# A change to a kernel

A Trainium2 kernel in raw Bass. Each change is traced through the code before it is run; then its result is given, and at the end why.

## The inputs

From the reference program:

~~~python
kernel_name = 'mk_adj_resnorm_d4_adj_r2_419e8f'
~~~

The reference program's inputs, by name, type and shape:

~~~text
x: float32 [64, 128, 256]
adj: float32 [64, 128, 128]
nodemask: bool [64, 128]
L0_gnn_W_qkv: float32 [256, 1536]
L0_gnn_W_out: float32 [512, 256]
L0_gnn_b_out: float32 [256]
L1_gnn_W1: float32 [512, 256]
L1_gnn_b1: float32 [512]
L1_gnn_gamma: float32 [512]
L1_gnn_beta: float32 [512]
L1_gnn_W2: float32 [256, 512]
L1_gnn_b2: float32 [256]
L2_gnn_Wv: float32 [256, 256]
L2_gnn_bv: float32 [256]
L2_gnn_aw: float32 [512, 1]
L2_gnn_ab: float32 [1]
L2_gnn_Wk: float32 [3, 256, 256]
L2_gnn_bk: float32 [3, 256]
L3_gnn_W: float32 [256, 512]
~~~

## The kernel

This version passes the check below. Parts that the changes do not touch are left out, as marked.

~~~python
from contextlib import ExitStack
import concourse.bass as bass
from concourse import mybir
F32 = mybir.dt.float32
F32R = mybir.dt.float32r
BF16 = mybir.dt.bfloat16
U8 = mybir.dt.uint8
ALU = mybir.AluOpType
ACT = mybir.ActivationFunctionType
AX_X = mybir.AxisListType.X
AX_XY = mybir.AxisListType.XY
P = 128
HEADS = 8
DH = 64
# ... lines 15 to 19 left out
SLOPE = 0.2
BIG = float(2.0 ** 100)
def gnn_stack_kernel(nc, x, adj, nodemask, W_qkv, W_out, b_out, W1, b1, gamma, beta, W2, b2,
                     Wv, bv, aw, ab, Wk, bk, W3, out):
    NG, N, D = x.shape
    G = 2
# ... lines 26 to 36 left out
    with ctx:
# ... lines 38 to 41 left out
        def at(name, shape, dt=F32, keep=True):
            size = 1
            for n in shape[1:]:
                size *= n
            size *= {F32: 4, F32R: 4, BF16: 2, U8: 1}[dt]
            t = nc.alloc_sbuf_tensor_at(name, shape, dt, offset=place[0])
            place[0] += (size + 31) // 32 * 32
            assert place[0] <= arena_base + free - 32, (name, place[0])
            return t
# ... lines 51 to 68 left out
        gate_c = at("gate_c", [P, 1])
        mask_ab = at("mask_ab", [P, 4])
# ... lines 71 to 75 left out
        mrow_l = at("mrow_l", [P, G, P], BF16)
        mrow_r = at("mrow_r", [P, G, P], BF16)
        xin = at("xin", [P, G, D])
        adj_in = at("adj_in", [P, G, P])
        mask_bc8 = at("mask_bc8", [P, G * P], U8)
        work_base = place[0]
        adjT = at("adjT", [P, G, P])
        adjTb = at("adjTb", [P, G, P])
        gate = at("gate", [P, G, P])
        gT = pair("gT", [P, G, P])
        aT = pair("aT", [P, G, P])
        HT = at("HT", [P, G, P])
        BHT = at("BHT", [P, G, P])
        DHn = at("DHn", [P, G, P])
        DHT = at("DHT", [P, G, P])
        AT = at("AT", [P, G, P])
        mbc = at("mbc", [P, G * P])
# ... lines 93 to 98 left out
        osb = at("osb", [P, HEADS, DH])
        oT = pair("oT", [P, G, IC, P])
        ys0 = at("ys0", [P, G, D])
        ysb = at("ysb", [P, G, D])
        x1 = at("x1", [P, G, D])
        x2 = at("x2", [P, G, D])
# ... lines 105 to 110 stand in the diff
        z01 = at("z01", [P, G, 2, D])
        e1 = at("e1", [P, G, P])
        e2 = at("e2", [P, G, P])
# ... lines 114 to 132 left out
        sj = at("sj", [P, G, 2])
# ... lines 134 to 165 left out
        PS = ctx.enter_context(nc.psum_tensor("PS", [P, 8, 512], F32))
        bA, bB, bD, bC, bE, bP, bQ, bR = range(8)
        def sem(name):
            return ctx.enter_context(nc.semaphore(name))
        ld_wqkv, ld_wout, ld_w1, ld_w2, ld_w3, ld_wk, ld_vec, ld_mask, ld_gb = (
            sem(n) for n in ("ld_wqkv", "ld_wout", "ld_w1", "ld_w2", "ld_w3", "ld_wk", "ld_vec", "ld_mask", "ld_gb"))
        ident_ok = sem("ident_ok")
        pool_const = sem("pool_const")
        set_flat = sem("set_flat")
        set_maskf = sem("set_maskf")
        set_beta = sem("set_beta")
        set_prod = sem("set_prod")
        set_wji = sem("set_wji")
        set_pe = sem("set_pe")
        set_copy = sem("set_copy")
        set_hi = sem("set_hi")
        set_lo = sem("set_lo")
        set_small = sem("set_small")
        x_in, a_in, m_in, y_out = (sem(n) for n in ("x_in", "a_in", "m_in", "y_out"))
# ... lines 185 to 204 stand in the diff
                                      "mv2", "xT3", "zb", "o3", "mv3", "hn", "x2", "x3"))
        (pool_resid1, pool_rsh, pool_rs1, pool_rs2, pool_aT, pool_z0, pool_out) = (
# ... lines 207 to 213 stand in the diff
            def done(self, ins):
                self.n += 1
                ins.then_inc(self.counter, 1)
                self.eng.wait_ge(self.counter, self.i * self.per_group + self.n)
# ... lines 218 to 239 left out
        splits.append((PS[:, bQ, :].rearrange("p (c d) -> p c d", c=DC), wvo[0][:, :, INNER:], wvo[1][:, :, INNER:],
# ... lines 241 to 250 left out
        def set_up_done(eng):
            eng.wait_ge(set_hi, N_SPLITS)
# ... lines 253 to 259 stand in the diff
        block = ctx.enter_context(nc.Block())
        @block.sync
        def _(sp):
            sp.dma_start(wqkv_raw[:].rearrange("p c h t d -> p c (h t d)"),
                         W_qkv.rearrange("(c p) n -> p c n", p=P)).then_inc(ld_wqkv, 16)
            sp.dma_start(w2_raw[:], W2.rearrange("(c p) n -> p c n", p=P)).then_inc(ld_w2, 16)
            sp.dma_start(w1_raw[:], W1.rearrange("(c p) n -> p c n", p=P)).then_inc(ld_w1, 16)
            sp.dma_start(wout_raw[:], W_out.rearrange("(c p) n -> p c n", p=P)).then_inc(ld_wout, 16)
            sp.dma_start(w3_raw[:], W3.rearrange("(c p) n -> p c n", p=P)).then_inc(ld_w3, 16)
            for k in range(3):
                sp.dma_start(wk_raw[:, k], Wk[k].rearrange("(c p) n -> p c n", p=P)).then_inc(ld_wk, 16)
            def load_group(i):
                sp.dma_start(adj_in[:], ag[:, bass.ds(i * G, G), :]).then_inc(a_in, 16)
                sp.dma_start(xin[:], xg[:, bass.ds(i * G, G), :]).then_inc(x_in, 16)
                sp.dma_start(mask_bc8[:], mask_rows[bass.ds(i, 1), :].rearrange("a n -> (a n)").partition_broadcast(P))\
                    .then_inc(m_in, 16)
            def used(i):
                sp.wait_ge(pe_adjT, i + 1)
                sp.wait_ge(pe_xT0, i + 1)
# ... lines 279 to 286 stand in the diff
            load_group(0)
            used(0)
            load_group(1)
            with sp.Fori(0, ITERS - 2) as j:
# ... lines 291 to 295 left out
            sp.wait_ge(y_out, 16 * ITERS)
        @block.tensor
        def _(pe):
# ... lines 299 to 305 left out
            def set_up():
# ... lines 307 to 344 left out
                pe.transpose(PS[:, bA, 0:NG], maskf[:], ident[0:NG, 0:NG]).then_inc(set_pe, 1)
# ... lines 346 to 361 left out
            def qk_(i, k):
                bank = (bC, bD)[k % 2]
                if k == 0:
                    pe.wait_ge(act_xT0, i + 1)
                    pe.wait_ge(dve_xT0, i + 1)
                    pe.wait_ge(dve_O, i * G)
                if k == 1:
                    pe.wait_ge(dve_y0, i * G)
                if k >= 2:
                    pe.wait_ge(act_qk, i * 4 + k - 1)
                for m in range(2 * k, 2 * k + 2):
                    t, h = m // 4, 2 * (m % 4)
                    for c in range(DC):
                        last = mm3(PS[:, bank, (m % 2) * G * P:(m % 2 + 1) * G * P],
                                   both(wqk, A, c, t, slice(h, h + 2)), both(xT0, A, c),
                                   start=(c == 0), stop=(c == DC - 1))
# ... lines 378 to 395 stand in the diff
                last.then_inc(pe_vo, 1)
            def DHT_(i):
                pe.wait_ge(dve_DH, i * G + G)
                for g in range(G):
                    last = pe.transpose(PS[:, bA, g * P:(g + 1) * P], DHn[:, g, :], ident[:])
                last.then_inc(pe_DHT, 1)
            def AT_(i):
                pe.wait_ge(act_DHT, i + 1)
                pe.wait_ge(pool_BHT, i * G + G)
                for g in range(G):
                    last = pe.matmul(PS[:, bA, g * P:(g + 1) * P], BHT[:, g, :], DHT[:, g, :], start=True, stop=True)
# ... lines 407 to 413 stand in the diff
                banks = ((bB, bD), (bC, bE))[t]
                for par in range(2):
                    p = par * DH
                    pe.matmul(PS[:, banks[par], :], mrow_l[p:p + DH, t, :],
                              mrow_r[p:p + DH, t:t + 1, :].to_broadcast([DH, HEADS // 2, P]),
                              start=True, stop=False, skip_group_check=True)
                for k in range(HEADS // 2):
                    for par in range(2):
                        p = par * DH
                        last = pe.matmul(PS[:, banks[par], k * P:(k + 1) * P], qk[p:p + DH, k, t, :],
                                         qk[p:p + DH, QKB // 2 + k, t, :], start=False,
                                         stop=(k == HEADS // 2 - 1), skip_group_check=True)
                last.then_inc(pe_S, 1)
# ... lines 427 to 442 left out
            def OT_(i, t, j):
                pe.wait_ge(dve_O, i * G + t + 1)
                if t == 0 and j is not None:
                    pe.wait_ge(act_Z2, j * G + 1)
                    pe.wait_ge(dve_Z2, j * G + 1)
                    pe.wait_ge(dve_sj, j * G + 1)
                for k in range(IC):
                    last = pe.transpose(PS[:, bQ, k * P:(k + 1) * P], osb[:, 2 * k:2 * k + 2, :], ident[:])
                last.then_inc(pe_OT, 1)
            def W_(i, t):
                pe.wait_ge(act_OT, i * G + t + 1)
                pe.wait_ge(dve_OT, i * G + t + 1)
                if t == 0:
                    pe.wait_ge(pool_gT, i + 1)
                dst = PS[:, (bB, bD)[t], 0:D]
                for k in range(IC):
# ... lines 459 to 470 stand in the diff
                pe.wait_ge(act_ax, j * G + g + 1)
                pe.wait_ge(dve_ax, j * G + g + 1)
                for c in range(DC):
                    last = mm3(PS[:, (bR, bP)[g], :], both(axT, A, g, c), both(w1t, A, c),
                               start=(c == 0), stop=(c == DC - 1))
# ... lines 476 to 481 stand in the diff
                last.then_inc(pe_hT, 1)
            def y1_(j, g):
                pe.wait_ge(act_hT, j * G + g + 1)
                pe.wait_ge(dve_hT, j * G + g + 1)
                for k in range(HC):
                    last = mm3(PS[:, (bP, bQ)[g], 0:D], both(hT, A, g, k), both(w2t, A, k),
                               start=(k == 0), stop=(k == HC - 1))
                last.then_inc(pe_y1, 1)
            def xT_(j, src, ready, done):
# ... lines 491 to 495 left out
                last.then_inc(done, 1)
            def Z_(j, g, i):
# ... lines 498 to 509 left out
                last.then_inc(pe_Z2, 1)
# ... lines 511 to 515 left out
            def T1_(j, g):
# ... lines 517 to 519 left out
                pe.wait_ge(dve_sj, j * G + G)
                pe.wait_ge(act_Z01, j * G + G)
                mm3(PS[:, (bA, bR)[g], 0:D + 2], both(alT, A, g), both(z2, A, g)).then_inc(pe_T1, 1)
            def T2_(j, g):
                pe.wait_ge(act_Y, j * G + g + 1)
                pe.wait_ge(dve_Yl, j * G + g + 1)
                mm3(PS[:, (bP, bA)[g], 0:D], both(alT, A, g), both(yT, A, g)).then_inc(pe_T2, 1)
            def Z3_(j, g):
                pe.wait_ge(act_xT3, j + 1)
                pe.wait_ge(dve_xT3, j + 1)
                for c in range(DC):
                    last = mm3(PS[:, (bP, bA)[g], :], both(xT2, A, c, g), both(w3t, A, c),
                               start=(c == 0), stop=(c == DC - 1))
                last.then_inc(pe_Z3, 1)
            def T3_(j, g):
                pe.wait_ge(pool_aT, j + 1)
                pe.wait_ge(act_za, j * G + g + 1)
                pe.wait_ge(act_zb, j * G + g + 1)
                pe.wait_ge(dve_zb, j * G + g + 1)
# ... lines 539 to 547 stand in the diff
                    h_(j, 0)
                    h_(j, 1)
                if F:
                    qk_(i, 3)
                    D_(i)
# ... lines 553 to 563 stand in the diff
                    y1_(j, 1)
                if F:
                    AT_(i)
# ... lines 567 to 576 left out
                    Z_(j, 1, i)
                    si_(j)
# ... lines 579 to 589 stand in the diff
                    T2_(j, 1)
                if F:
                    OT_(i, 1, j)
                    W_(i, 0)
                    W_(i, 1)
                if L:
# ... lines 596 to 599 left out
                if L:
                    qk_(n, 0)
                if B:
# ... lines 603 to 612 stand in the diff
            group(0, None, 1)
            group(1, 0, 2)
# ... lines 615 to 619 left out
        def _(act):
# ... lines 621 to 631 left out
            copy = ACT.Copy
            def set_up():
                def move(dst, src, n):
                    act.wait_ge(set_pe, n)
                    act.activation(dst, src, copy).then_inc(set_copy, 1)
# ... lines 637 to 639 left out
                for n, (src, hi, lo, factor, (ready, value)) in enumerate(splits):
                    act.wait_ge(ready, value)
                    if factor is None:
                        act.activation(hi, src, copy).then_inc(set_hi, 1)
                    else:
                        act.activation(hi, src, copy, scale=factor).then_inc(set_hi, 1)
                move(bw_bc[:], PS[:, bR, 0:D], SET_BW)
                move(mask33[:], PS[:, bA, 0:NG], SET_MASK)
            def adjT_(i):
                act.wait_ge(pe_adjT, i + 1)
                act.wait_ge(act_adjTb, i)
                act.activation(adjT[:].rearrange("p g n -> p (g n)"), PS[:, bA, 0:G * P], copy).then_inc(act_adjT, 1)
            def xT0_(i):
                act.wait_ge(pe_xT0, i + 1)
                act.activation(xT0[0][:].rearrange("p c g n -> p (c g n)"), PS[:, bB, :], copy).then_inc(act_xT0, 1)
            def gate_(i):
# ... lines 656 to 661 stand in the diff
            def carry(i):
                act.wait_ge(dve_al, i)
                act.wait_ge(pool_aT, i)
                act.activation(adjTb[:], adjT[:], copy).then_inc(act_adjTb, 1)
            def qk_(i, k):
                act.wait_ge(pe_qk, i * 4 + k + 1)
                act.activation(qk[:, 2 * k:2 * k + 2].rearrange("p m g n -> p (m g n)"),
                               PS[:, (bC, bD)[k % 2], :], copy).then_inc(act_qk, 1)
            def v_(i, g):
                bv_, bo_ = ((bB, bD), (bE, bC))[g]
                act.wait_ge(pe_v, i * G + g + 1)
                act.activation(vext[:, g, :, 0:DH], PS[:, bv_, :].rearrange("p (h d) -> p h d", h=HEADS), copy)\
# ... lines 674 to 676 left out
                act.activation(vo[0][:, g, :], PS[:, bo_, 0:D], copy, scale=m33[:, g:g + 1]).then_inc(act_vo, 1)
            def DHT_(i):
                act.wait_ge(pe_DHT, i + 1)
                act.activation(DHT[:].rearrange("p g n -> p (g n)"), PS[:, bA, 0:G * P], copy).then_inc(act_DHT, 1)
            def AT_(i):
                act.wait_ge(pe_AT, i + 1)
                act.activation(AT[:].rearrange("p g n -> p (g n)"), PS[:, bA, 0:G * P], copy).then_inc(act_AT, 1)
            def exp_(i, t):
                act.wait_ge(dve_sub, i * G + t + 1)
                act.activation(prob[:, t], prob[:, t], ACT.Exp, scale=SCALE).then_inc(act_exp, 1)
            def PT_(i, t):
                act.wait_ge(pe_PT, i * G + t + 1)
                act.activation(probT[:].rearrange("p (b k) n -> p b (k n)", b=2), PS[:, bB:bD + 1, :], copy)\
                    .then_inc(act_PT, 1)
            def OT_(i, t):
                act.wait_ge(pe_OT, i * G + t + 1)
                act.activation(oT[0][:, t].rearrange("p k n -> p (k n)"), PS[:, bQ, :], copy).then_inc(act_OT, 1)
# ... lines 694 to 706 stand in the diff
                act.activation(hid[:, g], hid[:, g], ACT.Relu).then_inc(act_relu, 1)
            def hT_(j, g):
                act.wait_ge(pe_hT, j * G + g + 1)
                act.activation(hT[0][:, g].rearrange("p k n -> p (k n)"), PS[:, (bQ, bR)[g], :], copy)\
                    .then_inc(act_hT, 1)
            def xT_(j, pe_done, done):
                act.wait_ge(pe_done, j + 1)
                act.activation(xT2[0][:].rearrange("p c g n -> p (c g n)"), PS[:, bR, :], copy).then_inc(done, 1)
            def Z_(j, g):
                act.wait_ge(pe_Z01, j * G + g + 1)
                act.activation(z01[:, g].rearrange("p t d -> p (t d)"), PS[:, (bP, bR)[g], :], copy)\
                    .then_inc(act_Z01, 1)
                act.wait_ge(pe_Z2, j * G + g + 1)
                act.activation(z2[0][:, g, 0:D], PS[:, (bQ, bA)[g], 0:D], copy).then_inc(act_Z2, 1)
            def E_(j, g):
                act.wait_ge(pe_si, j + 1)
                act.wait_ge(dve_sj, j * G + g + 1)
                src = PS[:, bP, g * P:(g + 1) * P]
                act.activation(e1[:, g], src, ACT.Exp, bias=sj[:, g, 0:1]).then_inc(act_E, 1)
                act.activation(e2[:, g], src, ACT.Exp, bias=sj[:, g, 1:2], scale=SLOPE).then_inc(act_E, 1)
            def Y_(j, g):
                act.wait_ge(dve_Y, j * G + g + 1)
                act.activation(yT[0][:, g], yv[:, g], copy).then_inc(act_Y, 1)
            def Z3_(j, g):
                act.wait_ge(pe_Z3, j * G + g + 1)
                act.activation(zb[0][:, g], PS[:, (bP, bA)[g], D:2 * D], copy).then_inc(act_zb, 1)
# ... lines 733 to 755 stand in the diff
                if F:
                    DHT_(i)
                if B:
# ... lines 759 to 766 stand in the diff
                    exp_(i, 0)
                if B:
# ... lines 769 to 783 left out
                if F:
                    OT_(i, 1)
                if L:
# ... lines 787 to 790 left out
                if L:
                    qk_(n, 0)
# ... lines 793 to 798 stand in the diff
            group(0, None, 1)
            group(1, 0, 2)
# ... lines 801 to 805 left out
        def _(dve):
            def f32(t):
                return t.bitcast(F32)
            def set_up():
# ... lines 810 to 813 left out
                dve.tensor_scalar(maskf[:], mask8[:], MIX, None, ALU.mult).then_inc(set_maskf, 1)
# ... lines 815 to 821 left out
                dve.tensor_reduce(wji[:], prod[:], AX_X, ALU.add).then_inc(set_wji, 1)
# ... lines 823 to 825 left out
                dve.tensor_reduce(bsum[:], bprod[:], AX_XY, ALU.add).then_inc(set_small, 1)
                dve.wait_ge(set_small, 1)
                dve.tensor_tensor(gate_c[:], bsum[:], ab_bc[:], ALU.add).then_inc(set_small, 1)
                dve.tensor_reduce(bk_bc[:], bk_raw[:].rearrange("p k d -> p d k"), AX_X, ALU.add).then_inc(set_small, 1)
                for n, (src, hi, lo, factor, (ready, value)) in enumerate(splits):
# ... lines 831 to 834 left out
                    else:
                        dve.scalar_tensor_tensor(lo, src, factor, f32(hi), ALU.mult, ALU.subtract).then_inc(set_lo, 1)
            def low_part(lo, src, hi, hi_ready, value, done):
                dve.wait_ge(hi_ready, value)
                dve.tensor_tensor(lo, src, f32(hi), ALU.subtract).then_inc(done, 1)
            def stats(step, src, n, g, done):
                step.done(dve.bn_stats(st[:, n, g], src))
                settle(dve)
                dve.bn_aggr(mv[:, n, g], st[:, n, g]).then_inc(done, 1)
            def normalise(dst, src, n, g, scale_ready, value, done):
                dve.wait_ge(scale_ready, value)
                dve.tensor_scalar(dst, src, mv[:, n, g, 0:1], rs[:, n, g, 1:2], ALU.subtract, ALU.mult)\
                    .then_inc(done, 1)
            def front(i):
# ... lines 849 to 852 left out
                def incidence():
# ... lines 854 to 861 left out
                    dve.tensor_reduce(degf[:], adj_in[:], AX_X, ALU.add).then_inc(dve_deg, 1)
                    dve.tensor_copy(m33[:], mask33[:, bass.ds(i * G, G)]).then_inc(dve_m33, 1)
                def Dn_():
# ... lines 865 to 871 left out
                    dve.wait_ge(act_u, i * G)
                    dve.tensor_tensor(rA[:], Dn[:], dcol[:, :, 1], ALU.mult).then_inc(dve_Dn, 1)
# ... lines 874 to 876 left out
                def vo_(g):
                    dve.wait_ge(act_vo, i * G + g + 1)
                    dve.scalar_tensor_tensor(vo[1][:, g], PS[:, (bD, bC)[g], 0:D], m33[:, g:g + 1], f32(vo[0][:, g]),
                                             ALU.mult, ALU.subtract).then_inc(dve_vo, 1)
                def scores(t):
                    dve.wait_ge(pe_S, i * G + t + 1)
# ... lines 883 to 898 left out
                def OT_(t):
                    low_part(oT[1][:, t].rearrange("p k n -> p (k n)"), PS[:, bQ, :],
                             oT[0][:, t].rearrange("p k n -> p (k n)"), act_OT, i * G + t + 1, dve_OT)
                def y0_(t):
                    dve.wait_ge(pe_y0, i * G + t + 1)
                    dve.wait_ge(pool_resid0, i + 1)
                    dve.tensor_tensor(ys0[:, t], PS[:, (bB, bD)[t], 0:D], ys0[:, t], ALU.add).then_inc(dve_y0, 1)
                    dve.wait_ge(dve_y0, i * G + t + 1)
                    stats(step, ys0[:, t], NORM0, t, dve_mv0)
                def x1_(t):
                    normalise(x1[:, t], ys0[:, t], NORM0, t, pool_rs0, i * G + t + 1, dve_x1)
                return step, xT0_, incidence, Dn_, vo_, max_, sub_, O_, OT_, y0_, x1_
# ... lines 911 to 917 stand in the diff
                    dve.tensor_tensor(hid[:, g], PS[:, (bR, bP)[g], :], b1_bc[:], ALU.add).then_inc(dve_hb, 1)
                def hstats_(g):
# ... lines 920 to 923 left out
                def hT_(g):
                    low_part(hT[1][:, g].rearrange("p k n -> p (k n)"), PS[:, (bQ, bR)[g], :],
                             hT[0][:, g].rearrange("p k n -> p (k n)"), act_hT, j * G + g + 1, dve_hT)
                def y1_(g):
                    dve.wait_ge(pe_y1, j * G + g + 1)
                    dve.wait_ge(pool_resid1, j * G + g + 1)
                    dve.wait_ge(pool_out, j * G)
                    step.done(dve.tensor_tensor(ysb[:, g], PS[:, (bP, bQ)[g], 0:D], resid[:, g], ALU.add))
                    stats(step, ysb[:, g], NORM1, g, dve_mv1)
                def x2_(g):
                    normalise(x2[:, g], ysb[:, g], NORM1, g, pool_rs1, j * G + g + 1, dve_x2)
                def xT_(hi_ready, done):
# ... lines 936 to 946 stand in the diff
                    dve.wait_ge(act_adjTb, j + 1)
                    step.done(dve.tensor_tensor(al[:], al[:], adjTb[:], ALU.mult))
                    step.done(dve.tensor_copy(alT[0][:], al[:]))
                    dve.tensor_tensor(alT[1][:], al[:], f32(alT[0][:]), ALU.subtract).then_inc(dve_al, 1)
                def Y_(g):
                    dve.wait_ge(pe_T1, j * G + g + 1)
                    dve.wait_ge(act_Z01, j * G + g + 1)
                    b = (bA, bR)[g]
                    step.done(dve.tensor_scalar(den[:, g:g + 1], PS[:, b, D:D + 1], DEN_EPS, None, ALU.add))
                    step.done(dve.reciprocal(rden[:, g:g + 1], den[:, g:g + 1]))
                    dve.scalar_tensor_tensor(yv[:, g], PS[:, b, 0:D], rden[:, g:g + 1], z01[:, g, 1], ALU.mult,
                                             ALU.add)\
# ... lines 959 to 961 left out
                def o2_(g):
                    dve.wait_ge(pe_T2, j * G + g + 1)
                    dve.wait_ge(pool_z0, j * G + g + 1)
                    dve.scalar_tensor_tensor(ysb[:, g], PS[:, (bP, bA)[g], 0:D], rden[:, g:g + 1], z01[:, g, 0],
                                             ALU.mult, ALU.add).then_inc(dve_o2, 1)
# ... lines 967 to 977 left out
                def o3_(g):
                    dve.wait_ge(pe_T3, j * G + g + 1)
                    dve.scalar_tensor_tensor(ysb[:, g], PS[:, (bQ, bE)[g], 0:D], degb[:, g:g + 1], za[:, g],
                                             ALU.mult, ALU.add).then_inc(dve_o3, 1)
                    dve.wait_ge(dve_o3, j * G + g + 1)
                    step.done(dve.scalar_tensor_tensor(ysb[:, g], ysb[:, g], 0.0, x3[:, g], ALU.max, ALU.add))
                    stats(step, ysb[:, g], NORM3, g, dve_mv3)
                return (step, ax_, hb_, hstats_, hn_, hT_, y1_, x2_, xT_, Z_, al_, Y_, Yl_, o2_, x3_, deg_, zb_,
                        o3_)
            def group(i, j, n):
                F, B, L = i is not None, j is not None, n is not None
                if F:
                    fstep, _, incidence, Dn_, vo_, max_, sub_, O_, fOT_, y0_, x1_ = front(i)
                if B:
# ... lines 992 to 999 stand in the diff
                if B:
                    hb_(0)
# ... lines 1002 to 1009 left out
                if B:
                    hT_(0)
# ... lines 1012 to 1024 left out
                    sub_(0)
                    max_(1)
                    sub_(1)
# ... lines 1028 to 1042 stand in the diff
                    O_(1)
                if B:
                    o2_(0)
                if F:
                    fOT_(1)
# ... lines 1048 to 1054 left out
                if L:
                    front(n)[1]()
                if B:
                    xT_(act_xT3, dve_xT3)
                if F:
                    y0_(1)
                    x1_(0)
                    x1_(1)
                if B:
# ... lines 1064 to 1069 stand in the diff
                if B:
                    assert bstep.n == DVE_BSTEPS, bstep.n
            set_up()
# ... lines 1073 to 1081 left out
        def _(pool):
            def set_up():
                pool.memset(ident[:], 0.0).then_inc(ident_ok, 1)
                pool.wait_ge(ident_ok, 1)
                pool.affine_select(out=ident[:], in_=ident[:], compare_op=ALU.not_equal, fill=1.0, base=0,
                                   pattern=[[-1, P]], channel_multiplier=1).then_inc(ident_ok, 1)
                pool.memset(vext[:, :, :, DH:VX], 1.0 / MIX).then_inc(pool_const, 1)
                pool.memset(z2[0][:, :, D:D + 2].bitcast(F32), 1.0).then_inc(pool_const, 1)
                pool.memset(z2[1][:, :, D:D + 2].bitcast(F32), 0.0).then_inc(pool_const, 1)
                pool.memset(wone[:, :, 1:2], 1.0).then_inc(pool_const, 1)
                pool.memset(wk2[0][:, :, D + 1:D + 2].bitcast(F32), 0.0).then_inc(pool_const, 1)
# ... lines 1093 to 1104 stand in the diff
            def scale(step, n, g, ready, value):
                pool.wait_ge(ready, value)
                step.done(pool.tensor_tensor(rs[:, n, g, 0:1], mv[:, n, g, 1:2], eps_c[:], ALU.add))
# ... lines 1108 to 1129 stand in the diff
                    for g in range(G):
                        pool.tensor_scalar(BHT[:, g], HT[:, g], Be[:, g:g + 1], None, ALU.mult)\
                            .then_inc(pool_BHT, 1)
                def resid_():
                    pool.wait_ge(x_in, i * 16 + 16)
                    pool.tensor_tensor(ys0[:], xin[:], bout_bc[:].unsqueeze(1).to_broadcast([P, G, D]), ALU.add)\
# ... lines 1136 to 1142 stand in the diff
                def gT_():
                    pool.wait_ge(act_gT, i + 1)
# ... lines 1145 to 1159 stand in the diff
                    scale(step, NORM1, g, dve_mv1, j * G + g + 1).then_inc(pool_rs1, 1)
                def rs2_(g):
                    scale(step, NORM2, g, dve_mv2, j * G + g + 1).then_inc(pool_rs2, 1)
                def out_(g):
                    step.done(scale(step, NORM3, g, dve_mv3, j * G + g + 1))
                    if g == 0:
                        pool.wait_ge(y_out, j * 16)
                    settle(pool)
                    pool.tensor_scalar(xout[:, g], ysb[:, g], mv[:, NORM3, g, 0:1], rs[:, NORM3, g, 1:2],
                                       ALU.subtract, ALU.mult).then_inc(pool_out, 1)
                def aT_():
                    pool.wait_ge(act_aT, j + 1)
                    pool.tensor_tensor(aT[1][:], adjTb[:], aT[0][:].bitcast(F32), ALU.subtract).then_inc(pool_aT, 1)
                def z0_(g):
                    pool.wait_ge(act_Z01, j * G + g + 1)
                    pool.tensor_tensor(z01[:, g, 0], z01[:, g, 0], bk_bc[:], ALU.add).then_inc(pool_z0, 1)
                return step, resid_, rsh_, rs1_, rs2_, out_, aT_, z0_
# ... lines 1177 to 1202 stand in the diff
                    rs2_(0)
                    rs2_(1)
                if F:
                    rs0_(0)
                    rs0_(1)
# ... lines 1208 to 1210 left out
                if F:
                    assert fstep.n == POOL_FSTEPS, fstep.n
                if B:
                    assert bstep.n == POOL_BSTEPS, bstep.n
# ... lines 1215 to 1244 left out
~~~

## The check

Each version is built for the chip and then run in the instruction-level simulator with its race detector on. The run must end, and the outputs must be finite and agree with the reference within bounds. A version can fail by a data race, a semaphore race, a deadlock, NaN or inf, wrong values, a read of memory that it has not written, or a refusal by the build. The simulator fills memory that was never written with NaN and refuses most reads of bytes that still belong to an earlier tile. The race detector takes semaphore waits and drains, with what follows from them, as order. Queue order serves between TensorE's matmuls and transposes, except in the row-tile case below; on another engine it does not order a compute instruction's write after an earlier compute instruction's read, whatever the distance. It also counts as data races, when nothing orders them, two engines on one PSUM bank and 32-partition quadrant, reads included; two matmuls from different row tiles of one tiling mode into one bank and quadrant; and two Pool instructions in which different Q7 cores both read or both write the same 16 partitions, the cores being counted from each operand's start partition. A wait on an engine's compute instruction covers its earlier compute instructions. Most reads of SBUF or PSUM bytes last written under another tensor's name are refused, padding included.

## Change 1, to the kernel above

~~~diff
--- before.py
+++ after.py
@@ -105,6 +105,7 @@
         x3 = at("x3", [P, G, D])
         xout = at("xout", [P, G, D])
         resid = at("resid", [P, G, D])
+        x1_twice = at("x1_twice", [P, G, D])
         axT = pair("axT", [P, G, DC, P])
         hid = at("hid", [P, G, DHID])
         hT = pair("hT", [P, G, HC, P])
@@ -185,20 +186,20 @@
         (pe_adjT, pe_xT0, pe_qk, pe_D, pe_v, pe_vo, pe_DHT, pe_AT, pe_S, pe_PT, pe_PV, pe_OT, pe_y0) = (
             sem("pe_" + n) for n in ("adjT", "xT0", "qk", "D", "v", "vo", "DHT", "AT", "S", "PT", "PV", "OT", "y0"))
         (act_adjT, act_xT0, act_gate, act_qk, act_v, act_vo, act_DHT, act_AT, act_exp, act_PT, act_OT,
-         act_gT, act_adjTb) = (
+         act_gT, act_adjTb, act_mrow, act_mbc) = (
             sem("act_" + n) for n in ("adjT", "xT0", "gate", "qk", "v", "vo", "DHT", "AT", "exp", "PT", "OT",
-                                        "gT", "adjTb"))
+                                        "gT", "adjTb", "mrow", "mbc"))
         (dve_xT0, dve_HT, dve_wone, dve_m33, dve_Be, dve_Dn, dve_DH, dve_vo, dve_sub, dve_O, dve_OT, dve_y0, dve_mv0,
          dve_deg, dve_x1) = (sem("dve_" + n) for n in ("xT0", "HT", "wone", "m33", "Be", "Dn", "DH", "vo", "sub", "O", "OT", "y0",
                                                 "mv0", "deg", "x1"))
-        (pool_mrow, pool_mbc, pool_resid0, pool_BHT, pool_gate, pool_gT, pool_rs0) = (
-            sem("pool_" + n) for n in ("mrow", "mbc", "resid0", "BHT", "gate", "gT", "rs0"))
+        (pool_resid0, pool_BHT, pool_gate, pool_gT, pool_rs0) = (
+            sem("pool_" + n) for n in ("resid0", "BHT", "gate", "gT", "rs0"))
         (pe_ax, pe_h, pe_hT, pe_y1, pe_xT2, pe_Z01, pe_Z2, pe_si, pe_T1, pe_T2, pe_xT3, pe_Z3, pe_T3) = (
             sem("pe_" + n) for n in ("ax", "h", "hT", "y1", "xT2", "Z01", "Z2", "si", "T1", "T2", "xT3", "Z3", "T3"))
         (act_ax, act_relu, act_hT, act_xT2, act_Z01, act_Z2, act_E, act_Y, act_xT3, act_za, act_zb,
-         act_u, act_aT) = (
+         act_u, act_aT, act_x1) = (
             sem("act_" + n) for n in ("ax", "relu", "hT", "xT2", "Z01", "Z2", "E", "Y", "xT3", "za", "zb", "u",
-                                        "aT"))
+                                        "aT", "x1"))
         (dve_ax, dve_hb, dve_mvh, dve_hT, dve_mv1, dve_xT2, dve_Z2, dve_sj, dve_al, dve_Y, dve_Yl, dve_o2,
          dve_mv2, dve_xT3, dve_zb, dve_o3, dve_mv3, dve_hn, dve_x2, dve_x3) = (
             sem("dve_" + n) for n in ("ax", "hb", "mvh", "hT", "mv1", "xT2", "Z2", "sj", "al", "Y", "Yl", "o2",
@@ -207,7 +208,7 @@
             sem("pool_" + n) for n in ("resid1", "rsh", "rs1", "rs2", "aT", "z0", "out"))
         dve_fstep, dve_bstep, pool_fstep, pool_bstep = (
             sem(n) for n in ("dve_fstep", "dve_bstep", "pool_fstep", "pool_bstep"))
-        DVE_FSTEPS, DVE_BSTEPS, POOL_FSTEPS, POOL_BSTEPS = 7 + 3 * G, 5 + 10 * G, 1 + G, 7 * G
+        DVE_FSTEPS, DVE_BSTEPS, POOL_FSTEPS, POOL_BSTEPS = 7 + 3 * G, 5 + 10 * G, 1 + G, 6 * G
         class Steps:
             def __init__(self, eng, counter, i, per_group):
                 self.eng, self.counter, self.i, self.per_group, self.n = eng, counter, i, per_group, 0
@@ -253,7 +254,7 @@
             eng.wait_ge(set_lo, N_SPLITS)
             eng.wait_ge(set_copy, N_COPIES)
             eng.wait_ge(set_small, N_SMALL)
-            eng.wait_ge(pool_const, 16)
+            eng.wait_ge(pool_const, 13)
         dve_past, pool_past = sem("dve_past"), sem("pool_past")
         def settle(eng):
             eng.sem_inc(dve_past if eng is nc.vector else pool_past, 1)
@@ -279,8 +280,8 @@
                 sp.wait_ge(dve_deg, i + 1)
                 sp.wait_ge(dve_DH, i * G + G)
                 sp.wait_ge(pool_resid0, i + 1)
-                sp.wait_ge(pool_mbc, i + 1)
-                sp.wait_ge(pool_mrow, i * 4 + 4)
+                sp.wait_ge(act_mbc, i + 1)
+                sp.wait_ge(act_mrow, i * 2 + 2)
             def store_group(j):
                 sp.wait_ge(pool_out, j * G + G)
                 sp.dma_start(og[:, bass.ds(j * G, G), :], xout[:]).then_inc(y_out, 16)
@@ -378,18 +379,19 @@
                 last.then_inc(pe_qk, 1)
             def D_(i):
                 pe.wait_ge(act_adjT, i + 1)
+                pe.wait_ge(dve_ax, i * G)
                 pe.wait_ge(dve_HT, i + 1)
                 pe.wait_ge(dve_wone, i + 1)
                 for g in range(G):
                     last = pe.matmul(PS[:, bA, 2 * g:2 * g + 2], HT[:, g, :], wone[:, g, :], start=True, stop=True)
                 last.then_inc(pe_D, 1)
             def v_(i, g):
-                pe.wait_ge(act_qk, i * 4 + 4)
                 bv_, bo_ = ((bB, bD), (bE, bC))[g]
                 for c in range(DC):
                     last = mm3(PS[:, bv_, :], both(xT0, A, c, g), both(wvo, A, c, slice(0, INNER)),
                                start=(c == 0), stop=(c == DC - 1))
                 last.then_inc(pe_v, 1)
+                pe.wait_ge(act_qk, i * 4 + 4)
                 for c in range(DC):
                     last = mm3(PS[:, bo_, 0:D], both(xT0, A, c, g), both(wvo, A, c, slice(INNER, INNER + D)),
                                start=(c == 0), stop=(c == DC - 1))
@@ -407,7 +409,7 @@
                 last.then_inc(pe_AT, 1)
             def S_(i, t):
                 if t == 0:
-                    pe.wait_ge(pool_mrow, i * 4 + 4)
+                    pe.wait_ge(act_mrow, i * 2 + 2)
                 pe.wait_ge(act_v, i * G + t + 1)
                 pe.wait_ge(act_vo, i * G + t + 1)
                 pe.wait_ge(dve_vo, i * G + t + 1)
@@ -459,12 +461,10 @@
                     mm3(dst, both(oT, A, t, k), both(wout, A, k), start=(k == 0), stop=False)
                 mm3(dst, both(gT, A, t), both(vo, A, t), start=False, stop=True).then_inc(pe_y0, 1)
             def ax_(j, g):
-                if g == 1:
-                    pe.wait_ge(dve_o3, j * G)
                 pe.wait_ge(dve_x1, j * G + g + 1)
                 pe.wait_ge(act_AT, j + 1)
                 for c in range(DC):
-                    last = pe.matmul(PS[:, (bP, bQ)[g], c * P:(c + 1) * P], x1[:, g, c * P:(c + 1) * P], AT[:, g, :],
+                    last = pe.matmul(PS[:, (bP, bA)[g], c * P:(c + 1) * P], x1[:, g, c * P:(c + 1) * P], AT[:, g, :],
                                      start=True, stop=True)
                 last.then_inc(pe_ax, 1)
             def h_(j, g):
@@ -476,6 +476,8 @@
                 last.then_inc(pe_h, 1)
             def hT_(j, g):
                 pe.wait_ge(dve_hn, j * G + g + 1)
+                if g == 0:
+                    pe.wait_ge(dve_o3, j * G)
                 for k in range(HC):
                     last = pe.matmul(PS[:, (bQ, bR)[g], k * P:(k + 1) * P], hid[:, g, k * P:(k + 1) * P], AT[:, g, :],
                                      start=True, stop=True)
@@ -539,9 +541,6 @@
                 mm3(PS[:, (bQ, bE)[g], 0:D], both(aT, A, g), both(zb, A, g)).then_inc(pe_T3, 1)
             def group(i, j, n):
                 F, B, L = i is not None, j is not None, n is not None
-                if B:
-                    ax_(j, 0)
-                    ax_(j, 1)
                 if F:
                     qk_(i, 2)
                 if B:
@@ -553,11 +552,9 @@
                     v_(i, 0)
                 if B:
                     hT_(j, 0)
+                    hT_(j, 1)
                 if F:
                     DHT_(i)
-                if B:
-                    hT_(j, 1)
-                if F:
                     v_(i, 1)
                 if B:
                     y1_(j, 0)
@@ -579,11 +576,11 @@
                 if F:
                     PV_(i, 0)
                     PT_(i, 1)
-                    OT_(i, 0, j)
                 if B:
                     T1_(j, 0)
                     T1_(j, 1)
                 if F:
+                    OT_(i, 0, j)
                     PV_(i, 1)
                 if B:
                     T2_(j, 0)
@@ -603,10 +600,14 @@
                     Z3_(j, 0)
                     Z3_(j, 1)
                     T3_(j, 0)
+                if F:
+                    ax_(i, 0)
                 if L:
                     qk_(n, 1)
                 if B:
                     T3_(j, 1)
+                if F:
+                    ax_(i, 1)
             set_up()
             set_up_done(pe)
             group(None, None, 0)
@@ -656,6 +657,14 @@
                 act.wait_ge(act_adjT, i + 1)
                 act.wait_ge(pool_gT, i)
                 act.activation(gate[:], adjT[:], ACT.Exp, scale=-1.0).then_inc(act_gate, 1)
+            def mask_(i):
+                act.wait_ge(m_in, i * 16 + 16)
+                act.wait_ge(pe_S, i * G)
+                act.wait_ge(pool_gate, i)
+                for dst, a in ((mrow_l, 0), (mrow_r, 2)):
+                    act.activation(dst[:].rearrange("p g n -> p (g n)"), mask_bc8[:], ACT.Identity,
+                                   bias=mask_ab[:, a + 1:a + 2], scale=mask_ab[:, a:a + 1]).then_inc(act_mrow, 1)
+                act.activation(mbc[:], mask_bc8[:], copy).then_inc(act_mbc, 1)
             def gT_(i):
                 act.wait_ge(pool_gate, i + 1)
                 act.activation(gT[0][:], gate[:], copy).then_inc(act_gT, 1)
@@ -694,13 +703,16 @@
             def u_(j, g):
                 act.wait_ge(dve_Dn, j + 1)
                 act.activation(resid[:, g], bw_bc[:], copy, scale=rA[:, g:g + 1]).then_inc(act_u, 1)
+            def x1_(j, g):
+                act.wait_ge(dve_x1, j * G + g + 1)
+                act.activation(x1_twice[:, g], x1[:, g], copy, scale=2.0).then_inc(act_x1, 1)
             def aT_(j):
                 act.wait_ge(pe_T3, j * G)
                 act.wait_ge(act_adjTb, j + 1)
                 act.activation(aT[0][:], adjTb[:], copy).then_inc(act_aT, 1)
             def ax_(j, g):
                 act.wait_ge(pe_ax, j * G + g + 1)
-                act.activation(axT[0][:, g].rearrange("p c n -> p (c n)"), PS[:, (bP, bQ)[g], 0:D], copy)\
+                act.activation(axT[0][:, g].rearrange("p c n -> p (c n)"), PS[:, (bP, bA)[g], 0:D], copy)\
                     .then_inc(act_ax, 1)
             def relu_(j, g):
                 act.wait_ge(dve_hb, j * G + g + 1)
@@ -733,23 +745,22 @@
                 act.activation(za[:, g], PS[:, (bP, bA)[g], 0:D], copy).then_inc(act_za, 1)
             def group(i, j, n):
                 F, B, L = i is not None, j is not None, n is not None
-                if B:
-                    ax_(j, 0)
-                    ax_(j, 1)
-                if F:
-                    qk_(i, 1)
+                if F:
+                    gate_(i)
                 if B:
                     u_(j, 0)
                     u_(j, 1)
                 if F:
-                    gate_(i)
                     qk_(i, 2)
                 if B:
                     relu_(j, 0)
+                    relu_(j, 1)
+                if F:
+                    qk_(i, 3)
+                    mask_(i)
+                if B:
                     aT_(j)
-                    relu_(j, 1)
-                if F:
-                    qk_(i, 3)
+                if F:
                     v_(i, 0)
                 if B:
                     hT_(j, 0)
@@ -759,8 +770,8 @@
                     hT_(j, 1)
                 if F:
                     v_(i, 1)
+                    AT_(i)
                     gT_(i)
-                    AT_(i)
                 if B:
                     xT_(j, pe_xT2, act_xT2)
                 if F:
@@ -793,6 +804,14 @@
                 if B:
                     Z3_(j, 0)
                     Z3_(j, 1)
+                if F:
+                    x1_(i, 0)
+                    ax_(i, 0)
+                if L:
+                    qk_(n, 1)
+                if F:
+                    ax_(i, 1)
+                    x1_(i, 1)
             set_up()
             set_up_done(act)
             group(None, None, 0)
@@ -911,7 +930,7 @@
             def back(j):
                 step = Steps(dve, dve_bstep, j, DVE_BSTEPS)
                 def ax_(g):
-                    low_part(axT[1][:, g].rearrange("p c n -> p (c n)"), PS[:, (bP, bQ)[g], 0:D],
+                    low_part(axT[1][:, g].rearrange("p c n -> p (c n)"), PS[:, (bP, bA)[g], 0:D],
                              axT[0][:, g].rearrange("p c n -> p (c n)"), act_ax, j * G + g + 1, dve_ax)
                 def hb_(g):
                     dve.wait_ge(pe_h, j * G + g + 1)
@@ -936,11 +955,12 @@
                     low_part(xT2[1][:].rearrange("p c g n -> p (c g n)"), PS[:, bR, :],
                              xT2[0][:].rearrange("p c g n -> p (c g n)"), hi_ready, j + 1, done)
                 def Z_(g):
+                    s = PS[:, (bQ, bA)[g], D:D + 1]
+                    dve.wait_ge(pe_Z2, j * G + g + 1)
+                    step.done(dve.tensor_tensor(sj[:, g, 0:1], s, gate_c[:], ALU.add))
+                    dve.tensor_scalar(sj[:, g, 1:2], sj[:, g, 0:1], SLOPE, None, ALU.mult).then_inc(dve_sj, 1)
                     low_part(z2[1][:, g, 0:D], PS[:, (bQ, bA)[g], 0:D], z2[0][:, g, 0:D], act_Z2, j * G + g + 1,
                              dve_Z2)
-                    s = PS[:, (bQ, bA)[g], D:D + 1]
-                    step.done(dve.tensor_tensor(sj[:, g, 0:1], s, gate_c[:], ALU.add))
-                    dve.tensor_scalar(sj[:, g, 1:2], sj[:, g, 0:1], SLOPE, None, ALU.mult).then_inc(dve_sj, 1)
                 def al_():
                     dve.wait_ge(act_E, j * 2 * G + 2 * G)
                     step.done(dve.tensor_tensor(al[:], e1[:], e2[:], ALU.max))
@@ -992,8 +1012,6 @@
                     (bstep, ax_, hb_, hstats_, hn_, hT_, y1_, x2_, xT_, Z_, al_, Y_, Yl_, o2_, x3_, deg_, zb_,
                      o3_) = back(j)
                 if B:
-                    ax_(0)
-                    ax_(1)
                     deg_()
                 if F:
                     incidence()
@@ -1028,15 +1046,16 @@
                 if B:
                     Z_(0)
                     Z_(1)
+                if B:
+                    al_()
                 if F:
                     O_(0)
-                if B:
-                    al_()
-                if F:
-                    fOT_(0)
                 if B:
                     Y_(0)
                     Y_(1)
+                if F:
+                    fOT_(0)
+                if B:
                     Yl_(0)
                     Yl_(1)
                 if F:
@@ -1064,6 +1083,10 @@
                     zb_(0)
                     zb_(1)
                     o3_(0)
+                if F:
+                    back(i)[1](0)
+                    back(i)[1](1)
+                if B:
                     o3_(1)
                 if F:
                     assert fstep.n == DVE_FSTEPS, fstep.n
@@ -1093,12 +1116,15 @@
                 pool.memset(wk2[1][:, :, D + 1:D + 2].bitcast(F32), 0.0).then_inc(pool_const, 1)
                 pool.memset(mhalf[:], -0.5).then_inc(pool_const, 1)
                 pool.memset(eps_c[:], LN_EPS).then_inc(pool_const, 1)
-                pool.memset(mrow_l[:], 0.0).then_inc(pool_const, 1)
-                pool.memset(mrow_r[:], 0.0).then_inc(pool_const, 1)
-                for col, first, second in ((0, BIG, 1.0), (1, -BIG, 0.0), (2, 0.0, BIG), (3, 1.0, -BIG)):
-                    pool.memset(mask_ab[:, col:col + 1], second).then_inc(pool_const, 1)
+                pool.memset(mask_ab[:], 0.0).then_inc(pool_const, 1)
+                rows = 2
                 for base in (0, DH):
-                    pool.wait_ge(pool_const, 14)
+                    for col, second in enumerate((1.0, 0.0, BIG, -BIG)):
+                        pool.wait_ge(pool_const, 9)
+                        last = pool.memset(mask_ab[base:base + rows, col:col + 1], second)
+                    last.then_inc(pool_const, 1)
+                pool.wait_ge(pool_const, 11)
+                for base in (0, DH):
                     for col, first in enumerate((BIG, -BIG, 0.0, 1.0)):
                         last = pool.memset(mask_ab[base:base + 1, col:col + 1], first)
                     last.then_inc(pool_const, 1)
@@ -1108,22 +1134,6 @@
                 return pool.tensor_tensor(rs[:, n, g, 1:2], rs[:, n, g, 0:1], mhalf[:], ALU.pow)
             def front(i):
                 step = Steps(pool, pool_fstep, i, POOL_FSTEPS)
-                def mask_(j):
-                    pool.wait_ge(m_in, i * 16 + 16)
-                    pool.wait_ge(pe_S, i * G)
-                    pool.wait_ge(pool_rs0, i * G)
-                    if j is not None:
-                        pool.wait_ge(pool_out, j * G)
-                    settle(pool)
-                    for base in (0, DH):
-                        rows = mask_bc8[base:base + 2, :]
-                        for dst, a in ((mrow_l, 0), (mrow_r, 2)):
-                            pool.tensor_scalar(dst[base:base + 2].rearrange("p g n -> p (g n)"), rows,
-                                               mask_ab[base:base + 2, a:a + 1], mask_ab[base:base + 2, a + 1:a + 2],
-                                               ALU.mult, ALU.add).then_inc(pool_mrow, 1)
-                    pool.wait_ge(pool_mrow, i * 4 + 4)
-                    settle(pool)
-                    pool.tensor_copy(mbc[:], mask_bc8[:]).then_inc(pool_mbc, 1)
                 def operator():
                     pool.wait_ge(dve_Be, i + 1)
                     settle(pool)
@@ -1136,7 +1146,7 @@
                         .then_inc(pool_resid0, 1)
                 def gate_():
                     pool.wait_ge(act_gate, i + 1)
-                    pool.wait_ge(pool_mbc, i + 1)
+                    pool.wait_ge(act_mbc, i + 1)
                     flat = gate[:].rearrange("p g n -> p (g n)")
                     step.done(pool.tensor_tensor(gate[:], gate[:], adjT[:], ALU.add))
                     pool.tensor_tensor(flat, flat, mbc[:], ALU.mult).then_inc(pool_gate, 1)
@@ -1145,15 +1155,14 @@
                     pool.tensor_tensor(gT[1][:], gate[:], gT[0][:].bitcast(F32), ALU.subtract).then_inc(pool_gT, 1)
                 def rs0_(t):
                     scale(step, NORM0, t, dve_mv0, i * G + t + 1).then_inc(pool_rs0, 1)
-                return step, mask_, operator, resid_, gate_, gT_, rs0_
+                return step, operator, resid_, gate_, gT_, rs0_
             def back(j):
                 step = Steps(pool, pool_bstep, j, POOL_BSTEPS)
                 def resid_(g):
                     pool.wait_ge(act_u, j * G + g + 1)
                     step.done(pool.tensor_tensor(resid[:, g], resid[:, g], b2_bc[:], ALU.add))
-                    pool.wait_ge(dve_x1, j * G + g + 1)
-                    step.done(pool.tensor_tensor(resid[:, g], resid[:, g], x1[:, g], ALU.add))
-                    pool.tensor_tensor(resid[:, g], resid[:, g], x1[:, g], ALU.add).then_inc(pool_resid1, 1)
+                    pool.wait_ge(act_x1, j * G + g + 1)
+                    pool.tensor_tensor(resid[:, g], resid[:, g], x1_twice[:, g], ALU.add).then_inc(pool_resid1, 1)
                 def rsh_(g):
                     scale(step, NORMH, g, dve_mvh, j * G + g + 1).then_inc(pool_rsh, 1)
                 def rs1_(g):
@@ -1177,26 +1186,26 @@
             def group(i, j, n):
                 F, B = i is not None, j is not None
                 if F:
-                    fstep, mask_, operator, fresid_, gate_, gT_, rs0_ = front(i)
+                    fstep, operator, fresid_, gate_, gT_, rs0_ = front(i)
                 if B:
                     bstep, resid_, rsh_, rs1_, rs2_, out_, aT_, z0_ = back(j)
-                if F:
-                    mask_(j)
-                if B:
-                    resid_(0)
-                if F:
-                    operator()
                 if B:
                     rsh_(0)
                     rsh_(1)
+                if F:
+                    operator()
+                if B:
+                    resid_(0)
                     resid_(1)
                 if F:
-                    fresid_()
                     gate_()
-                    gT_()
                 if B:
                     rs1_(0)
                     rs1_(1)
+                if F:
+                    gT_()
+                    fresid_()
+                if B:
                     aT_()
                     z0_(0)
                     z0_(1)
~~~

### Trace

1. The hunks, in order.
- Adds `x1_twice` [P,G,D], F32.
- Adds `act_mrow`, `act_mbc`, `act_x1`; drops `pool_mrow`, `pool_mbc`.
- `POOL_BSTEPS` 7*G to 6*G; `pool_const` 16 to 13.
- sync `used`: waits on `act_mbc` and `act_mrow`.
- PE: `D_` gains `dve_ax >= i*G`; `v_` takes its `act_qk` wait after the first bank; `S_` waits `act_mrow`; `ax_` g=1 goes from bQ to bA; `hT_` g=0 takes the `dve_o3` wait.
- PE order: `ax_` goes to the end of the previous group, `hT_(j,1)` goes before `DHT_`, `OT_(i,0,j)` after T1.
- ACT: new `mask_` and `x1_`; `ax_` and `qk_(n,1)` go to the group's end; `aT_`, `gT_` and `gate_` are reordered.
- DVE: `ax_` bank; `Z_` puts the `sj` part before `low_part`, behind `pe_Z2`; `al_` and `fOT_` are reordered; `ax_` goes to the end.
- Pool: `mask_ab` set-up, no `mask_`, `resid_` reads `x1_twice`, new order.

2. `x1_twice`: is it written before it is read? ACT `x1_(i,g)` waits `dve_x1` i*G+g+1, writes all of slice g and increments `act_x1`. Pool `resid_(g)` of the next group waits `act_x1` j*G+g+1 with j the old i. The next overwrite comes after ACT `gT_`, which waits `pool_gate` i+1, and Pool issues `gate_` after both `resid_`. Its size is 2*256*4 = 2048 bytes; the total cannot be formed from the printed lines.

3. Counts. The `pool_const` increments are vext, two z2, wone, two wk2, mhalf, eps_c and mask_ab, making 9. Two second-row `last` increments give 11 and two first-row ones 13, matching `wait_ge(pool_const, 13)`. The row memsets wait for 9, so the full memset has landed; the first-row ones wait for 11. Pool back steps per g are resid 1, rsh 1, rs1 1, rs2 1 and out 2, which is 6, matching `6 * G`.

4. ACT `mask_`: `mask_ab` holds (1,0,BIG,-BIG) in rows 1 and 65, (BIG,-BIG,0,1) in rows 0 and 64, and 0 elsewhere. The output is `scale*in+bias`, as the Trainium skill states on its ScalarE page, so the other rows come out 0, as the removed memsets left them. WAR for mrow is held by `pe_S` i*G, and for mbc by `pool_gate` i. sync waits `act_mrow` 2i+2 and `act_mbc` i+1 before it reloads `mask_bc8`. Closed.

5. Bank bA for `ax_(i,1)`: are earlier readers done? With B, `T3_(j,1)` just before it waits `act_za`, `act_zb` and `dve_zb` at j*G+2, the readers of Z3 in bA. In group 0 without B, `qk_(1,0)` on PE waits `act_xT0` 2; whether ACT copies adjT(1) before that lies in left-out lines. The next bA writer in the following group, `D_(i)`, waits `dve_ax` i*G, and DVE waits `act_ax` in turn. Bank bP for `ax_(i,0)` is held by the waits of `T3_(j,0)`.

6. bQ and bE: the `dve_o3` wait left `ax_(j,1)`. `hT_(j,0)` is now the first bQ user and waits `dve_o3` j*G; `v_(i,1)`, the bE user, comes after it on PE. In `v_(i,0)` the first part writes bB, whose xT0 readers `qk_(i,0)` waited for. The second part writes bD after `act_qk` i*4+4. Closed.

7. Deadlock at the group's end. PE: T3_0, ax_0, qk_(n,1), T3_1, ax_1. ACT: x1_0, ax_0, qk_(n,1), ax_1, x1_1. DVE: o3_0, ax_0, ax_1, o3_1. `ax_(i,1)` on PE needs only `dve_x1` and `act_AT`, both met earlier, so DVE ax_1 is reached before o3_1 without a cycle.

8. Pool lost `mask_` with its `pool_out` j*G wait. `out_` rewrites rs[NORM3] column 1, which the preceding group's `tensor_scalar` on Pool read. The new group's `step.done` waits a later Pool instruction first, and that covers the earlier ones. For ys0, `fresid_` comes after `rsh_`, whose `dve_mvh` of j follows DVE x1_(j). Closed.

9. DVE `Z_`. The new lines are `dve.wait_ge(pe_Z2, j * G + g + 1)` and then `tensor_tensor(sj[:, g, 0:1], s, gate_c[:], ALU.add)` with `s = PS[:, (bQ, bA)[g], D:D + 1]`. ACT `Z_` does `act.wait_ge(pe_Z2, j * G + g + 1)` and then reads `PS[:, (bQ, bA)[g], 0:D]`, incrementing `act_Z2`. For j=0, g=0 both engines start from `pe_Z2 >= 1` and both read bank bQ on all four quadrants. Does anything order them? Before the change `low_part` came first, so DVE waited `act_Z2 >= 1` before it touched the bank. Now that wait stands after the `s` read. ACT's Z2 read in turn waits for nothing that DVE posts after the `s` read: its `dve_sj` wait is in `E_`, which needs `pe_si` and is not in `Z_`. PE's increment of `pe_Z2` releases both.

10. Could the disjoint columns save it? ACT takes columns 0 to 255, DVE column 256; both are in one 2 KiB bank. The Trainium skill, in its PSUM page, says that two engines on one bank and quadrant collide, ScalarE read with VectorE read included, even at disjoint columns. The check counts reads too. The same holds for g=1 in bA: ACT's Z2 read there and DVE's `s` read both need only `pe_Z2 >= 2`. DVE has by then waited `act_Z2 >= 1`, which covers only ACT's g=0 read.

11. Other reorderings: `al_` before `O_(0)` and OT after T1 need PE and ACT work whose exact order is partly left out. No cycle shows in the printed lines. `hT_(j,1)` before `DHT_` needs `dve_hn`, which has no printed dependence on `pe_DHT`.

12. Weighing: the `s` read against ACT's z2 copy is unordered in every group that has B, from j=0 onwards, and the detector works from ordering rather than luck. The rest closes or rests on unseen space and order. The forecast is a data race of the PSUM bank kind, in bQ first.

Verdict before the run: it fails with a data race (chance of passing: 4 in 100).

### Result

The version failed with a data race.

~~~text
PsumBankConflict: PSUM bank conflict (core 0): DVE READ(PS) and the earlier Activation READ(PS) both use PSUM bank 6, partitions 0-31, and nothing orders them: the earlier instruction is Activation instruction #91 and engine DVE is only synchronized with Activation instructions through #88.
Prior Instruction I-2052 : ACT Activation wait:S[pe_Z2]>=1 out=[dt.float32r@z2_hi_79_set:[[516, 128], [1, 256]]] in=[dt.float32@PS_set+3072:[[4096, 128], [1, 256]], 0, 1, 0] func=ActivationFunctionType.Copy  update:S[act_Z2]++1
Current Instruction I-2651 : DVE TensorTensor wait:S[pe_Z2]>=1 out=[dt.float32@sj_150_set:[[4, 128], [1, 1]]] in=[dt.float32@PS_set+3328:[[4096, 128], [1, 1]], dt.float32@gate_c_74_set:[[1, 128], [1, 1]]] op=AluOpType.add  update:S[dve_bstep]++1
~~~

## Trying a fix

Steps 9 and 10 found it: DVE I-2651, the `sj` add, reads column 256 of bank 6 (bQ) behind `pe_Z2` >= 1, as does Activation I-2052, instruction #91, while DVE is synchronized only through #88. The repair must put ACT's copy before the `s` read, for both values of `g`.

~~~diff
--- before.py
+++ after.py
@@ -957,5 +957,5 @@
                 def Z_(g):
                     s = PS[:, (bQ, bA)[g], D:D + 1]
-                    dve.wait_ge(pe_Z2, j * G + g + 1)
+                    dve.wait_ge(act_Z2, j * G + g + 1)
                     step.done(dve.tensor_tensor(sj[:, g, 0:1], s, gate_c[:], ALU.add))
                     dve.tensor_scalar(sj[:, g, 1:2], sj[:, g, 0:1], SLOPE, None, ALU.mult).then_inc(dve_sj, 1)
~~~

ACT posts `act_Z2` after its copy, itself behind `pe_Z2`, so the new wait orders the `s` read after both the copy and the matmul, in bQ and bA. ACT's `Z_` needs nothing from this DVE step, so no cycle arises, and no count changes. `dve_sj` now precedes the low-part read; `OT_` still waits `dve_Z2`, but `T1_` likely relies on left-out waits. That and the unseen reordered banks are the remaining risk. Chance of passing: 82 in 100.

The patched version passed the check.

The pass confirms that waiting for `act_Z2` removes the conflict for both `g`; it was not run on a chip. The patch cures the fault and keeps `sj` ahead of `low_part`, giving up its overlap with ACT's copy. Two phrases in the cause fail: "as does Activation I-2052" (ACT reads columns 0 to 255, not 256) and "must put ACT's copy before" (either order serves). The forecast guessed at the left-out waits of `T1_`.

## Why change 1 failed

The deciding rule stands in the check and on the Trainium skill's PSUM page: two engines on one bank and quadrant collide, two reads included, even at disjoint columns. In the passing kernel `low_part` came first in DVE's `Z_`, and its wait on `act_Z2` also kept the `s` read behind ACT's copy. On a chip overlapping reads raise `PSUM_COLLISION` and can return wrong data, so it could be harmed if the two reads overlap; not run there.

The trace in hindsight. The forecast was right, and steps 9 and 10 decided it. One step is false in its detail. Step 7: "`ax_(i,1)` on PE needs only `dve_x1` and `act_AT`" leaves out queue order: `T3_(j,1)` stands before it on PE, with its waits on `act_za`, `act_zb` and `dve_zb` at j*G+2. Those come from work ahead of `ax_` on ACT and DVE, so the conclusion of no cycle holds. Steps 5 and 11 rested partly on left-out lines, and step 2 left the space total open; the patched version, which keeps the rest of the change, settles these for the simulator.

To carry over. When a PSUM access on one engine is moved ahead of a wait on another engine's semaphore, check whether that wait alone kept the two engines' accesses to the same bank and quadrant apart, even for two reads of disjoint columns.
